# A change to a kernel

A Trainium2 kernel in raw Bass. Each change is traced through the code before it is run; then its result is given, and at the end why.

## The inputs

The reference program's inputs, by name, type and shape:

~~~text
L0_attn_x: float32 [2, 2048, 128]
L0_attn_Wq: float32 [128, 128]
L0_attn_Wk: float32 [128, 128]
L0_attn_Wv: float32 [128, 128]
L0_attn_Wo: float32 [128, 128]
L0_attn_delta: float32 [128]
L0_attn_G1: float32 [128, 64]
L0_attn_G2: float32 [64, 128]
L0_attn_norm_w: float32 [128]
L0_ffn_wqkv: float32 [2, 128, 1536]
L0_ffn_q_scale: float32 [2, 64]
L0_ffn_k_scale: float32 [2, 64]
L0_ffn_wo: float32 [2, 512, 128]
L0_ffn_ln_g: float32 [2, 128]
L0_ffn_ln_b: float32 [2, 128]
L0_ffn_w1: float32 [2, 128, 682]
L0_ffn_b1: float32 [2, 682]
L0_ffn_w2: float32 [2, 341, 128]
L0_ffn_b2: float32 [2, 128]
L0_c: float32 [2, 128]
L0_wmod: float32 [128, 768]
L1_attn_W_A: float32 [16, 128]
L1_attn_W_V: float32 [128, 128]
L1_attn_W_O: float32 [128, 128]
L1_attn_b_O: float32 [128]
L1_ffn_gate_w: float32 [16, 128]
L1_ffn_expert_w: float32 [16, 128, 128]
L1_ffn_expert_b: float32 [16, 128]
L1_c: float32 [2, 128]
L1_wmod: float32 [128, 768]
~~~

## The kernel

This version passes the check below. Parts that the changes do not touch are left out, as marked.

~~~python
from contextlib import ExitStack
import concourse.bass as bass
import numpy as np
from concourse import mybir
F32 = mybir.dt.float32
BF16 = mybir.dt.bfloat16
U32 = mybir.dt.uint32
ALU = mybir.AluOpType
ACT = mybir.ActivationFunctionType
AX_X = mybir.AxisListType.X
P = 128
B, T, E = 2, 2048, 128
NT = T // P
TILES = B * NT
# ... lines 15 to 21 stand in the diff
MAX_EXP = float(np.exp(20.0))
MAX_SIG = 1e18
DEPTH, WH, WD, WIN = 2, 8, 64, 64
INNER = WH * WD
QK_SCALE = 8.0
NEG = -1e30
HID = int(E * 4 * 2 / 3)
HCH = [(0, 128), (128, 128), (256, HID - 256)]
CH, CD = 16, 8
NE = 16
class Steps:
    def __init__(self, sem, *names):
        self.sem, self.names, self.n = sem, names, 0
# ... lines 35 to 39 left out
    def at(self, name, i):
        if isinstance(i, int):
            i = min(i, TILES - 1)
        return (i + self.base + PRIMED) * len(self.names) + self.names.index(name) + 1
def prime(eng, steps):
    for s in steps:
        eng.sem_inc(s.sem, PRIMED * len(s.names))
def pipeline(eng, stages, n=TILES):
    lag = max(k for _, k in stages)
    start = -(-lag // RING) * RING
    for s in range(start):
        for f, k in stages:
            if 0 <= s - k:
                f(s - k, (s - k) % RING)
    with eng.Fori(0, (n - start) // RING) as j:
        for u in range(RING):
            for f, k in stages:
                f(j * RING + (start + u - k), (start + u - k) % RING)
    for s in range(n, n + lag):
        for f, k in stages:
            if s - k < n:
                f(s - k, (s - k) % RING)
def rows_bc(ap, n):
    return ap.unsqueeze(1).broadcast_to([ap.shape[0], n, ap.shape[1]])
# ... lines 64 to 67 left out
class Core:
    def __init__(self, nc, ctx, inp):
        self.nc, self.ctx, self.inp = nc, ctx, inp
        self.psum = ctx.enter_context(nc.psum_tensor("psum", [P, 8, BANK], F32))
        self.bank = [self.psum[:, k, :] for k in range(8)]
# ... lines 73 to 83 left out
    def sem(self, ctx, name):
        return ctx.enter_context(self.nc.semaphore(name))
SA, CA, GA, SB, CB, GB = range(6)
def setup(c):
    nc, inp = c.nc, c.inp
    with ExitStack() as ctx:
# ... lines 90 to 102 left out
        with nc.Block() as block:
            @block.sync
            def _(sp):
                for k, name in enumerate(("L0_c", "L1_c")):
                    sp.dma_start(cT[:, 2 * k:2 * k + 2], inp[name].rearrange("b e -> e b")).then_inc(loaded, 16)
                for k, name in enumerate(("L0_wmod", "L1_wmod")):
# ... lines 109 to 113 left out
            def _(act):
                act.wait_ge(loaded, 16 * (LOADS + 1))
                nc.scalar.activation(ex[:, :], cT[:, :], ACT.Exp, scale=-1.0).then_inc(act_done, 1)
            @block.vector
            def _(dve):
# ... lines 119 to 128 left out
                for r in range(4):
                    dve.wait_ge(pe_done, r + 1)
                    for h, (lo, hi) in enumerate(((0, 512), (512, 768))):
                        nc.vector.tensor_copy(flat[:, r, lo:hi], c.bank[2 * r + h][:, 0:hi - lo]).then_inc(vec, 1)
# ... lines 133 to 150 left out
            def _(pe):
                pe.wait_ge(vec, 5)
                for r in range(4):
                    nc.tensor.matmul(c.bank[2 * r][:, :], lhs[:, r, :], wmod[:, r // 2, 0:512], start=True, stop=True)
                    nc.tensor.matmul(c.bank[2 * r + 1][:, 0:256], lhs[:, r, :], wmod[:, r // 2, 512:768],
# ... lines 156 to 160 left out
        st = sb(f"{tag}_st", [P, TILES, 6])
# ... lines 162 to 192 left out
def modulate(c, eng, st, rows, i, block, shift, scale):
    b = i // NT
    eng.tensor_tensor(rows, rows, c.mod[:, block, b, scale, :], ALU.mult).then_inc(st("scaled"), 1)
    eng.wait_ge(st.sem, st.at("scaled", i))
    eng.tensor_tensor(rows, rows, c.mod[:, block, b, shift, :], ALU.add).then_inc(st("shifted"), 1)
def linear_attention(c):
# ... lines 199 to 202 left out
    with ExitStack() as ctx:
# ... lines 204 to 221 left out
        last = ring("last", 1)
# ... lines 223 to 229 left out
        og, osq, oT = ring("og", E), ring("osq", E), ring("oT", E)
        ms, rr = ring("ms", GH), ring("rr", GH)
        loaded, pre = c.sem(ctx, "la_loaded"), c.sem(ctx, "la_pre")
        st = lambda name, *names: c.steps(ctx, "la_" + name, *names)
        v_norm = st("v_norm", "norm", "scaled", "shifted")
        p_h, a_h = st("p_h", "hT"), st("a_h", "hT")
# ... lines 236 to 255 left out
        p_oT, a_oT = st("p_oT", "oT"), st("a_oT", "oT")
# ... lines 257 to 284 left out
        with nc.Block() as block:
            @block.vector
            def _(dve):
# ... lines 288 to 296 left out
                def keys(i, u):
# ... lines 298 to 301 left out
                    nc.vector.tensor_scalar(last[:, u, :], cum[:, u, P - 1:P], -1.0, None, ALU.mult)\
                      .then_inc(v_kq("last"), 1)
# ... lines 304 to 313 left out
                def scaled(i, u):
# ... lines 315 to 317 left out
                    nc.vector.tensor_tensor(ke[:, u, :, :], dec[:, u, 1:NLEV + 1, :],
                                            rows_bc(kq[:, u, 0, :], NLEV), ALU.mult).then_inc(v_qk("ke"), 1)
# ... lines 320 to 351 left out
                def residual(i, u):
# ... lines 353 to 379 left out
            def _(act):
# ... lines 381 to 388 left out
                def o_columns(i, u):
                    act.wait_ge(p_oT.sem, p_oT.at("oT", i))
                    nc.scalar.activation(oT[:, u, :], tr[:, P:2 * P], ACT.Copy).then_inc(a_oT("oT"), 1)
                def decays(i, u):
                    act.wait_ge(v_kq.sem, v_kq.at("last", i))
                    nc.scalar.activation(dstart[:, u, :], cum[:, u, :], ACT.Exp, scale=-1.0,
                                         bias=reset[:, bass.ds(i, 1)]).then_inc(a_dec("start"), 1)
# ... lines 396 to 404 left out
                def projections(i, u):
                    act.wait_ge(p_proj.sem, p_proj.at("g1", i))
                    nc.scalar.activation(ex[:, u, 0, :], proj[:, 0:P], ACT.Exp, bias=delta[:, 0:1], scale=-1.0)\
                      .then_inc(a_proj("exz"), 1)
                    nc.scalar.activation(ex[:, u, 1, :], proj[:, P:2 * P], ACT.Exp, scale=-1.0)\
# ... lines 410 to 414 left out
                def sigmoids(i, u):
                    act.wait_ge(v_clip.sem, v_clip.at("exy", i))
                    nc.scalar.activation(ln[:, u, :, :], ex[:, u, :, :], ACT.Ln, bias=1.0).then_inc(a_sig("ln"), 1)
                    act.wait_ge(a_sig.sem, a_sig.at("ln", i))
                    nc.scalar.activation(sg[:, u, :, :], ln[:, u, :, :], ACT.Exp, scale=-1.0).then_inc(a_sig("sg"), 1)
                def gate(i, u):
                    act.wait_ge(v_att.sem, v_att.at("clip", i))
                    nc.scalar.activation(lg[:, u, :], eg[:, u, :], ACT.Ln, bias=1.0).then_inc(a_gate("ln"), 1)
                    act.wait_ge(a_gate.sem, a_gate.at("ln", i))
                    nc.scalar.activation(sgate[:, u, :], lg[:, u, :], ACT.Exp, scale=-1.0).then_inc(a_gate("sg"), 1)
                def h_columns(i, u):
                    act.wait_ge(p_h.sem, p_h.at("hT", i))
                    nc.scalar.activation(hT[:, u, :], small[:, 0:P], ACT.Copy).then_inc(a_h("hT"), 1)
                nc.scalar.preload_act_table_set("natural_log_exp_and_others")
                pipeline(act, [(kend_rows, 3), (square, 4), (o_columns, 5), (decays, 2), (projections, 1),
                               (gate, 3), (sigmoids, 1), (h_columns, 0)])
            @block.tensor
            def _(pe):
                def output(i, u):
# ... lines 434 to 437 left out
                    for h in range(GH):
                        m = nc.tensor.matmul(out[:, GD * h:GD * h + GD], attn[:, u, h, :],
                                             v[:, u, GD * h:GD * h + GD], start=False, stop=True,
                                             skip_group_check=True)
# ... lines 442 to 445 left out
                def scores(i, u):
                    pe.wait_ge(v_qk.sem, v_qk.at("ke", i))
                    for k in range(NLEV):
                        pe.wait_ge(v_att.sem, v_att.at("m3" if k < 4 else "m4", i - 1))
                        for h in range(GH):
                            s = slice(GD * h, GD * h + GD)
# ... lines 452 to 457 left out
                    pe.wait_ge(a_oT.sem, a_oT.at("oT", i - 3))
# ... lines 459 to 461 left out
                def o_turn(i, u):
                    pe.wait_ge(a_kend.sem, a_kend.at("eg", i + 2))
                    pe.wait_ge(v_on.sem, v_on.at("on", i))
                    nc.tensor.transpose(tr[:, P:2 * P], og[:, u, :], c.ident[:, :]).then_inc(p_oT("oT"), 1)
                def project(i, u):
                    pe.wait_ge(a_h.sem, a_h.at("hT", i))
# ... lines 468 to 476 left out
                def o_project(i, u):
                    pe.wait_ge(a_oT.sem, a_oT.at("oT", i))
                    pe.wait_ge(a_h.sem, a_h.at("hT", i + 4))
                    nc.tensor.matmul(small[:, 0:P], oT[:, u, :], wog[:, i // NT, :], start=True, stop=True)\
                      .then_inc(p_wo("wo"), 1)
                def h_turn(i, u):
                    pe.wait_ge(v_norm.sem, v_norm.at("shifted", i))
                    pe.wait_ge(v_x.sem, v_x.at("x", i - 5))
                    pe.wait_ge(a_h.sem, a_h.at("hT", i - 1))
                    nc.tensor.transpose(small[:, 0:P], rows[:, u, :], c.ident[:, :]).then_inc(p_h("hT"), 1)
                pipeline(pe, [(output, 4), (scores, 3), (o_turn, 5), (project, 1), (o_project, 5), (h_turn, 0)])
def start_layers(c, y):
    nc = c.nc
    with ExitStack() as ctx:
        v_norm = c.steps(ctx, "sl_norm", "norm", "scaled", "shifted")
        with nc.Block() as block:
# ... lines 493 to 496 left out
            def _(dve):
                dve.wait_ge(v_norm.sem, PRIMED * 3)
# ... lines 499 to 502 left out
def end_layers(c, y):
    nc = c.nc
    with ExitStack() as ctx:
        done = c.sem(ctx, "el_done")
        with nc.Block() as block:
            @block.vector
            def _(dve):
                for b in range(B):
                    t = slice(b * NT, b * NT + NT)
                    nc.vector.tensor_tensor(y[:, t, :], y[:, t, :], rows_bc(c.mod[:, 0, b, GB, :], NT), ALU.mult)\
# ... lines 513 to 515 left out
def windowed_attention(c, y, ctx):
    nc, inp, bk = c.nc, c.inp, c.bank
# ... lines 518 to 520 left out
    tabs = sb("wa_tabs", [P, 4, NT, WD])
    scales = sb("wa_scales", [P, 4, WD])
    bias32 = sb("wa_bias32", [P, 2, P])
    bias = sb("wa_bias", [P, 2, P], BF16)
    identb = sb("wa_identb", [P, P], BF16)
# ... lines 526 to 532 left out
    ss, rn, rq = ring("ss", 2 * WH), ring("rn", 2 * WH), ring("rq", WH)
    qr, kr = ring("qr", INNER), ring("kr", INNER)
    tmp = pair("tmp", 2, INNER)
    qT, kT = pair("qT", WH // 2, P), pair("kT", WH // 2, P)
    kbT = pair("kbT", WH // 2, WIN)
    mx, nb, rs, rrs = (ring(n, WH) for n in ("mx", "nb", "rs", "rrs"))
    pr = pair("p", WH, P)
    pT = pair("pT", 2, WH // 2, P)
    ob, oT = pair("o", INNER), pair("oT", INNER // P, P)
    loaded, pre = c.sem(ctx, "wa_loaded"), c.sem(ctx, "wa_pre")
    st = lambda name, *names: c.steps(ctx, "wa_" + name, *names)
    g_stage = st("g_stage", "rows")
    p_h, a_h = st("p_h", "hT"), st("a_h", "lo", "hi", "carry")
    p_qkv = st("p_qkv", "q", "k", "v")
    a_sq = st("a_sq", "q", "k", "v")
    v_rot = st("v_rot", "q1", "q2", "q3", "k1", "k2", "k3")
    v_ss = st("v_ss", "sum", "clip")
    g_rot = st("g_rot", "q", "pow", "k", "vlo", "vhi")
# ... lines 551 to 559 stand in the diff
    p_oT, a_oT = st("p_oT", "oT"), st("a_oT", "oT")
    p_wo, v_y = st("p_wo", "wo"), st("v_y", "y")
    every = [g_stage, p_h, a_h, p_qkv, a_sq, v_rot, v_ss, g_rot, v_scale, p_turn, a_turn, p_sim, v_max, a_exp,
             p_pT, a_pT, p_pv, v_o, p_oT, a_oT, p_wo, v_y]
    def prepare():
        with nc.Block() as block:
            @block.gpsimd
            def _(gp):
                prime(gp, every)
                nc.gpsimd.memset(kbT[...], 0.0)
# ... lines 570 to 576 left out
            def _(dve):
                nc.vector.tensor_copy(identb[:, :], c.ident[:, :]).then_inc(pre, 1)
                dve.wait_ge(loaded, 32)
                nc.vector.tensor_copy(bias[...], bias32[...]).then_inc(pre, 1)
                dve.wait_ge(pre, 2)
    def load_layer(l):
        n = 10
        with nc.Block() as block:
            @block.sync
            def _(sp):
                li = bass.ds(l, 1)
                sp.dma_start(tabs[...], inp["rotations"]).then_inc(loaded, 16)
                for k, name in enumerate(("L0_ffn_q_scale", "L0_ffn_k_scale")):
                    row = inp[name][li, :]
                    h = WD // 2
                    for dst, lo in ((scales[:, 2 * k, :], 0), (scales[:, 2 * k + 1, 0:h], h),
                                    (scales[:, 2 * k + 1, h:WD], 0)):
                        w = dst.shape[1]
                        sp.dma_start(dst, row[:, lo:lo + w].broadcast_to([P, w])).then_inc(loaded, 16)
# ... lines 596 to 600 left out
            def _(dve):
                dve.wait_ge(loaded, l * (16 * 9) + 16 * 11)
                for k in range(4):
                    nc.vector.tensor_tensor(tabs[:, k, :, :], tabs[:, k, :, :], rows_bc(scales[:, k, :], NT),
                                            ALU.mult).then_inc(pre, 1)
                dve.wait_ge(pre, 4 * l + 6)
                dve.nop(nofuse=True)
    def run(l):
        for s in every:
            s.base = l * TILES
        q_bank, k_bank, v_bank, hw_bank, turn_bank, even, odd, o_bank = bk
        heads = lambda ap: ap.rearrange("p (h d) -> p h d", d=WD)
        with nc.Block() as block:
# ... lines 614 to 620 stand in the diff
                    gp.wait_ge(g_rot.sem, g_rot.at("vhi", i - 1))
                    gp.wait_ge(v_rot.sem, v_rot.at("q3", i))
                    nc.gpsimd.tensor_tensor(qr[:, u, :], qr[:, u, :], tmp[:, u % 2, 0, :], ALU.add)\
                      .then_inc(g_rot("q"), 1)
                    gp.wait_ge(v_ss.sem, v_ss.at("clip", i))
                    nc.gpsimd.tensor_tensor(rn[:, u, :], ss[:, u, :], c.minus_half[:, 0:2 * WH], ALU.pow)\
                      .then_inc(g_rot("pow"), 1)
                    gp.wait_ge(v_rot.sem, v_rot.at("k3", i))
                    nc.gpsimd.tensor_tensor(kr[:, u, :], kr[:, u, :], tmp[:, u % 2, 1, :], ALU.add)\
                      .then_inc(g_rot("k"), 1)
                    gp.wait_ge(a_sq.sem, a_sq.at("v", i))
                    gp.wait_ge(g_rot.sem, g_rot.at("k", i))
# ... lines 633 to 641 stand in the diff
                    for k, (name, bank, dst) in enumerate((("q", q_bank, qr), ("k", k_bank, kr))):
                        src, out, cross = heads(bank), heads(dst[:, u, :]), heads(tmp[:, u % 2, k, :])
                        cos, sin = tabs[:, 2 * k, i % NT, :], tabs[:, 2 * k + 1, i % NT, :]
                        h = WD // 2
                        dve.wait_ge(a_sq.sem, a_sq.at(name, i))
                        nc.vector.tensor_tensor(out, src, rows_bc(cos, WH), ALU.mult).then_inc(v_rot(name + "1"), 1)
                        nc.vector.tensor_tensor(cross[:, :, 0:h], src[:, :, h:WD], rows_bc(sin[:, 0:h], WH),
                                                ALU.mult).then_inc(v_rot(name + "2"), 1)
                        nc.vector.tensor_tensor(cross[:, :, h:WD], src[:, :, 0:h], rows_bc(sin[:, h:WD], WH),
                                                ALU.mult).then_inc(v_rot(name + "3"), 1)
                def norms(i, u):
                    nc.vector.tensor_reduce(ss[:, u, :], sq[:, u % 2, :, :].rearrange("p a (h d) -> p (a h) d", d=WD),
                                            AX_X, ALU.add).then_inc(v_ss("sum"), 1)
                    dve.wait_ge(v_ss.sem, v_ss.at("sum", i))
                    nc.vector.tensor_scalar_max(ss[:, u, :], ss[:, u, :], 1e-24).then_inc(v_ss("clip"), 1)
                def scale(i, u):
                    dve.wait_ge(g_rot.sem, g_rot.at("pow", i))
                    nc.vector.tensor_scalar(rq[:, u, :], rn[:, u, 0:WH], QK_SCALE, None, ALU.mult)\
                      .then_inc(v_scale("rq"), 1)
                    dve.wait_ge(g_rot.sem, g_rot.at("k", i))
                    kh = heads(kr[:, u, :])
# ... lines 663 to 676 stand in the diff
                    dve.wait_ge(v_o.sem, v_o.at("rrs", i))
                    dve.wait_ge(p_pv.sem, p_pv.at("o", i))
                    nc.vector.tensor_tensor(heads(ob[:, u % 2, :]), heads(o_bank), cols_bc(rrs[:, u, :], WD), ALU.mult)\
                      .then_inc(v_o("o"), 1)
# ... lines 681 to 687 stand in the diff
                    act.wait_ge(p_oT.sem, p_oT.at("oT", i))
                    nc.scalar.activation(oT[:, u % 2, :, :].rearrange("p c t -> p (c t)"), turn_bank, ACT.Copy)\
                      .then_inc(a_oT("oT"), 1)
                def squares(i, u):
                    for k, (name, bank) in enumerate((("q", q_bank), ("k", k_bank))):
                        act.wait_ge(p_qkv.sem, p_qkv.at(name, i))
                        nc.scalar.activation(sq[:, u % 2, k, :], bank, ACT.Square).then_inc(a_sq(name), 1)
                    act.wait_ge(p_qkv.sem, p_qkv.at("v", i))
                    nc.scalar.activation(ks[:, u, :], v_bank, ACT.Copy).then_inc(a_sq("v"), 1)
                def turned(name, dst):
                    def f(i, u):
                        act.wait_ge(p_turn.sem, p_turn.at(name, i))
                        nc.scalar.activation(dst[:, u % 2, :, :].rearrange("p c t -> p (c t)"), turn_bank, ACT.Copy)\
                          .then_inc(a_turn(name), 1)
                        if name == "kT":
                            last = turn_bank.rearrange("p (c t) -> p c t", t=P)[:, :, WIN:P]
                            nc.scalar.activation(kbT[:, (u + 1) % 2, :, :], last, ACT.Copy,
                                                 scale=keep[:, bass.ds(i + 1, 1)]).then_inc(a_turn("kbT"), 1)
                    return f
                def p_columns(i, u):
                    for r, (name, bank) in enumerate((("even", even), ("odd", odd))):
                        act.wait_ge(p_pT.sem, p_pT.at(name, i))
                        nc.scalar.activation(pT[:, u % 2, r, :, :].rearrange("p c t -> p (c t)"), bank, ACT.Copy)\
                          .then_inc(a_pT(name), 1)
                def h_columns(i, u):
                    h = E // 2
                    act.wait_ge(p_h.sem, p_h.at("hT", i))
                    nc.scalar.activation(hT[0:h, u, 0:P], hw_bank[0:h, 0:P], ACT.Copy).then_inc(a_h("lo"), 1)
                    nc.scalar.activation(hT[h:P, u, 1:P + 1], hw_bank[h:P, 0:P], ACT.Copy).then_inc(a_h("hi"), 1)
                    act.wait_ge(a_h.sem, a_h.at("hi", i - 1))
# ... lines 718 to 737 stand in the diff
                    m.then_inc(p_oT("oT"), 1)
                def qkv(i, u):
                    pe.wait_ge(a_h.sem, a_h.at("carry", i))
                    for k, (name, bank) in enumerate((("q", q_bank), ("k", k_bank), ("v", v_bank))):
                        if name == "v":
                            pe.wait_ge(a_sq.sem, a_sq.at("v", i - 1))
                        else:
                            pe.wait_ge(v_rot.sem, v_rot.at(name + "3", i - 1))
                        nc.tensor.matmul(bank, hT[:, u, 0:P], wqkv[:, INNER * k:INNER * k + INNER], start=True,
# ... lines 747 to 753 stand in the diff
                                             stop=k == n - 1)
# ... lines 755 to 768 stand in the diff
                        m.then_inc(p_pT(name), 1)
                def turn_k(i, u):
                    pe.wait_ge(v_scale.sem, v_scale.at("k", i))
                    pe.wait_ge(a_turn.sem, a_turn.at("qT", i))
                    for k in range(WH // 2):
                        m = nc.tensor.transpose(turn_bank[:, P * k:P * k + P], kr[:, u, P * k:P * k + P],
                                                c.ident[:, :])
                    m.then_inc(p_turn("kT"), 1)
                def values(i, u):
                    pe.wait_ge(a_pT.sem, a_pT.at("odd", i))
                    pe.wait_ge(v_o.sem, v_o.at("o", i - 1))
                    pe.wait_ge(g_rot.sem, g_rot.at("vlo", i))
                    for h in range(WH):
                        p, d = pT[:, u % 2, h % 2, h // 2, :], slice(WD * h, WD * h + WD)
                        nc.tensor.matmul(o_bank[0:WIN, d], p[:, 0:WIN], vm[:, u, d], start=True, stop=True)
                        m = nc.tensor.matmul(o_bank[WIN:P, d], p[:, WIN:P], ks[:, u, d], start=True, stop=True)
# ... lines 785 to 812 stand in the diff
    sb = c.sb(ctx)
    w1 = sb("ml_w1", [P, 2 * HID])
    w2 = sb("ml_w2", [P, len(HCH), E])
    b1 = sb("ml_b1", [P, 2, len(HCH)])
    lng = sb("ml_ln", [P, 2])
    keep = sb("ml_keep", [P, TILES + 1])
    ring = lambda name, *shape: sb("ml_" + name, [P, RING, *shape])
    rows, hT, hn, hnT = ring("rows", E), ring("hT", P + 1), ring("hn", E), ring("hnT", P)
# ... lines 821 to 823 left out
    st = lambda name, *names: c.steps(ctx, "ml_" + name, *names)
    g_stage = st("g_stage", "rows")
    p_h, a_h = st("p_h", "hT"), st("a_h", "lo", "hi", "carry")
# ... lines 827 to 833 left out
    v_mul = st("v_mul", "m0", "m1", "m2")
    p_down, v_y = st("p_down", "y"), st("v_y", "y")
    every = [g_stage, p_h, a_h, p_back, v_ln, g_ln, v_hn, p_hn, a_hn, p_up, a_gelu, v_mul, p_down, v_y]
# ... lines 837 to 848 left out
    def load_layer(l):
        with nc.Block() as block:
            @block.sync
            def _(sp):
# ... lines 853 to 856 left out
                for k, (lo, w) in enumerate(HCH):
                    sp.dma_start(w2[0:w, k, :], w2d[lo:lo + w, :]).then_inc(loaded, 16)
                    for g in range(2):
                        sp.dma_start(b1[0:w, g, k:k + 1], b1d[g * HID + lo:g * HID + lo + w, :]).then_inc(loaded, 16)
# ... lines 861 to 865 left out
    def run(l):
# ... lines 867 to 869 left out
        with nc.Block() as block:
            @block.gpsimd
            def _(gp):
                def stage(i, u):
# ... lines 874 to 879 left out
                pipeline(gp, [(stage, 0), (inverse_std, 1)])
            @block.vector
            def _(dve):
# ... lines 883 to 895 left out
                def multiply(i, u):
                    dve.wait_ge(p_up.sem, p_up.at("a", i))
                    for k, (_, w) in enumerate(HCH):
# ... lines 899 to 902 left out
                def residual(i, u):
                    dve.wait_ge(p_down.sem, p_down.at("y", i))
                    nc.vector.tensor_tensor(y[:, i, :], y[:, i, :], y_bank[:, 0:E], ALU.add).then_inc(v_y("y"), 1)
                pipeline(dve, [(statistics, 1), (residual, 3), (multiply, 2), (normalize, 1)])
            @block.scalar
            def _(act):
                def h_columns(i, u):
                    h = E // 2
                    act.wait_ge(p_h.sem, p_h.at("hT", i))
                    nc.scalar.activation(hT[0:h, u, 0:P], h_bank[0:h, 0:P], ACT.Copy).then_inc(a_h("lo"), 1)
                    nc.scalar.activation(hT[h:P, u, 1:P + 1], h_bank[h:P, 0:P], ACT.Copy).then_inc(a_h("hi"), 1)
                    act.wait_ge(a_h.sem, a_h.at("hi", i - 1))
                    nc.scalar.activation(hT[h:P, u, 0:1], hT[h:P, (u - 1) % RING, P:P + 1], ACT.Copy,
                                         scale=keep[h:P, bass.ds(i, 1)]).then_inc(a_h("carry"), 1)
                def hn_columns(i, u):
                    act.wait_ge(p_hn.sem, p_hn.at("hnT", i))
                    nc.scalar.activation(hnT[:, u, :], hn_bank[:, 0:P], ACT.Identity, scale=lng[:, 0:1],
                                         bias=lng[:, 1:2]).then_inc(a_hn("hnT"), 1)
                def gelu(i, u):
                    act.wait_ge(p_up.sem, p_up.at("g", i))
                    for k, (_, w) in enumerate(HCH):
                        nc.scalar.activation(gl[0:w, u, k, :], g_bank[0:w, P * k:P * k + P], ACT.Gelu,
                                             bias=b1[0:w, 1, k:k + 1]).then_inc(a_gelu(f"g{k}"), 1)
                nc.scalar.preload_act_table_set("gelu_and_others")
                pipeline(act, [(hn_columns, 2), (h_columns, 0), (gelu, 2)])
            @block.tensor
            def _(pe):
# ... lines 930 to 933 left out
                def down(i, u):
                    pe.wait_ge(v_mul.sem, v_mul.at("m2", i))
                    pe.wait_ge(v_y.sem, v_y.at("y", i - 1))
                    for k, (_, w) in enumerate(HCH):
# ... lines 938 to 941 left out
                def turn_back(i, u):
                    pe.wait_ge(a_h.sem, a_h.at("carry", i))
                    pe.wait_ge(v_hn.sem, v_hn.at("hn", i - 1))
                    nc.tensor.transpose(back_bank[:, 0:P], hT[:, u, 0:P], c.ident[:, :]).then_inc(p_back("h"), 1)
                def turn_h(i, u):
                    pe.wait_ge(g_stage.sem, g_stage.at("rows", i))
                    pe.wait_ge(a_h.sem, a_h.at("carry", i - 1))
                    nc.tensor.transpose(h_bank[:, 0:P], rows[:, u, :], c.ident[:, :]).then_inc(p_h("hT"), 1)
                def up(i, u):
                    pe.wait_ge(a_hn.sem, a_hn.at("hnT", i))
                    for name, bank, off in (("g", g_bank, HID), ("a", a_bank, 0)):
# ... lines 953 to 956 left out
                        for k, (lo, w) in enumerate(HCH):
                            m = nc.tensor.matmul(bank[0:w, P * k:P * k + P], w1[:, off + lo:off + lo + w],
# ... lines 959 to 962 left out
def causal_convolution(c):
    nc, inp, bk = c.nc, c.inp, c.bank
    PAIRS = B * CH
    with ExitStack() as ctx:
# ... lines 967 to 977 left out
        rows, hT, orow, oT = (ring(n, w) for n, w in (("rows", P), ("hT", 2 * P), ("orow", P), ("oT", P)))
        toep = ring("toep", T)
        zpad = nc.dram_tensor("cv_zpad", (PAIRS, P + T), F32).ap()
        loaded, turned, evac = c.sem(ctx, "cv_loaded"), c.sem(ctx, "cv_turned"), c.sem(ctx, "cv_evac")
        pre, vec, spread = c.sem(ctx, "cv_pre"), c.sem(ctx, "cv_vec"), c.sem(ctx, "cv_spread")
        expo = c.sem(ctx, "cv_exp")
        st = lambda name, *names: c.steps(ctx, "cv_" + name, *names)
        v_norm = st("v_norm", "norm", "scaled", "shifted")
        p_h, a_h = st("p_h", "hT"), st("a_h", "hT")
        p_zv, a_zv = st("p_zv", "z", "v"), st("a_zv", "z", "v")
        p_conv, v_conv = st("p_conv", "o"), st("v_conv", "o")
        g_o, p_oT, a_oT, p_wo = st("g_o", "rows"), st("p_oT", "oT"), st("a_oT", "oT"), st("p_wo", "wo")
        v_x = st("v_x", "bias", "x")
        toep_in = [c.sem(ctx, f"cv_toep_in{u}") for u in range(RING)]
        with nc.Block() as block:
# ... lines 993 to 1004 left out
            def _(pe):
# ... lines 1006 to 1008 left out
                nc.tensor.transpose(bk[0][:, 2 * P:2 * P + CH], w_in[0:CH, 2, :], c.ident[0:CH, 0:CH])\
                  .then_inc(turned, 1)
            @block.vector
            def _(dve):
                dve.wait_ge(turned, 1)
# ... lines 1014 to 1021 left out
        with nc.Block() as block:
# ... lines 1023 to 1031 left out
            def _(pe):
                def turn_h(i, u):
                    pe.wait_ge(v_norm.sem, v_norm.at("shifted", i))
                    pe.wait_ge(a_h.sem, a_h.at("hT", i - 1))
# ... lines 1036 to 1038 left out
                def project(i, u):
                    pe.wait_ge(a_h.sem, a_h.at("hT", i))
# ... lines 1041 to 1047 left out
            def _(act):
                def h_columns(i, u):
                    act.wait_ge(p_h.sem, p_h.at("hT", i))
                    nc.scalar.activation(hT[:, u, :], bk[0][:, 0:2 * P], ACT.Copy).then_inc(a_h("hT"), 1)
                def outputs(i, u):
                    act.wait_ge(p_zv.sem, p_zv.at("v", i))
                    zflat = zs[:, :, :].rearrange("h b t -> h (b t)")
                    nc.scalar.activation(zflat[:, bass.ds(i * P, P)], bk[1][0:CH, 0:P], ACT.Copy,
                                         scale=float(CD ** -0.5)).then_inc(a_zv("z"), 1)
# ... lines 1057 to 1083 left out
        with nc.Block() as block:
# ... lines 1085 to 1093 left out
            def _(pe):
                def convolve(s, u):
# ... lines 1096 to 1098 left out
                    for m in range(NT):
                        v = vall[:, bass.ds(b * NT, NT - m), bass.ds(h * CD, CD)]
                        mm = nc.tensor.matmul(bk[u % 2][:, CD * m:P].rearrange("p (n d) -> p n d", d=CD),
                                              toep[:, u, P * m:P * m + P], v, start=m == 0, stop=True,
                                              skip_group_check=True)
# ... lines 1104 to 1114 left out
        with nc.Block() as block:
            @block.gpsimd
            def _(gp):
                def stage(i, u):
                    gp.wait_ge(p_oT.sem, p_oT.at("oT", i - RING))
# ... lines 1120 to 1123 left out
            def _(pe):
                def turn_o(i, u):
                    pe.wait_ge(g_o.sem, g_o.at("rows", i))
                    pe.wait_ge(a_oT.sem, a_oT.at("oT", i - 1))
                    nc.tensor.transpose(bk[0][:, 0:P], orow[:, u, :], c.ident[:, :]).then_inc(p_oT("oT"), 1)
                def project(i, u):
                    pe.wait_ge(a_oT.sem, a_oT.at("oT", i))
# ... lines 1131 to 1135 left out
            def _(act):
                def o_columns(i, u):
                    act.wait_ge(p_oT.sem, p_oT.at("oT", i))
                    nc.scalar.activation(oT[:, u, :], bk[0][:, 0:P], ACT.Copy).then_inc(a_oT("oT"), 1)
                pipeline(act, [(o_columns, 0)])
            @block.vector
            def _(dve):
                def residual(i, u):
                    x = c.x[:, i, :]
                    nc.vector.tensor_tensor(x, x, bog[:, i // NT, :], ALU.add).then_inc(v_x("bias"), 1)
                    dve.wait_ge(v_x.sem, v_x.at("bias", i))
# ... lines 1147 to 1149 left out
def experts(c, out_ap):
    nc, inp, bk = c.nc, c.inp, c.bank
    with ExitStack() as ctx:
# ... lines 1153 to 1167 left out
        loaded, turned, pre = c.sem(ctx, "ex_loaded"), c.sem(ctx, "ex_turned"), c.sem(ctx, "ex_pre")
        copied, moved, stored = c.sem(ctx, "ex_copied"), c.sem(ctx, "ex_moved"), c.sem(ctx, "ex_stored")
        st = lambda name, *names: c.steps(ctx, "ex_" + name, *names)
        v_norm, g_norm = st("v_norm", "norm"), st("g_norm", "scaled", "shifted")
        p_h, a_h = st("p_h", "hT"), st("a_h", "hT")
        p_gate = st("p_gate", "logits")
        v_max, a_exp = st("v_max", "max", "neg"), st("a_exp", "exp")
# ... lines 1175 to 1180 left out
        with nc.Block() as block:
# ... lines 1182 to 1208 left out
            def _(pe):
                pe.wait_ge(loaded, 64)
                for e in range(NE):
                    m = nc.tensor.transpose(bk[e // 4][:, P * (e % 4):P * (e % 4) + P], w_in[:, e, :], c.ident[:, :])
                    if e % 4 == 3:
                        m.then_inc(turned, 1)
                nc.tensor.transpose(bk[4][:, 0:NE], gate_in[...], c.ident[0:NE, 0:NE]).then_inc(turned, 1)
            @block.scalar
            def _(act):
                for k in range(NE // 4):
                    act.wait_ge(turned, k + 1)
                    nc.scalar.activation(wT[:, BANK * k:BANK * k + BANK], bk[k], ACT.Copy).then_inc(copied, 1)
                act.wait_ge(turned, NE // 4 + 1)
                nc.scalar.activation(gateT[...], bk[4][:, 0:NE], ACT.Copy).then_inc(copied, 1)
        h_bank, gate_bank = bk[6], bk[7]
        with nc.Block() as block:
            @block.vector
            def _(dve):
# ... lines 1227 to 1229 left out
                def gate_max(i, u):
                    dve.wait_ge(p_gate.sem, p_gate.at("logits", i))
                    nc.vector.tensor_reduce(zmax[:, u, :], gate_bank[:, 0:NE], AX_X, ALU.max)\
                      .then_inc(v_max("max"), 1)
                    dve.wait_ge(v_max.sem, v_max.at("max", i))
                    nc.vector.tensor_scalar(zneg[:, u, :], zmax[:, u, :], -1.0, None, ALU.mult)\
                      .then_inc(v_max("neg"), 1)
                def choose(i, u):
                    def after(name):
                        dve.wait_ge(v_top.sem, v_top.at(name, i))
                    dve.wait_ge(a_exp.sem, a_exp.at("exp", i))
# ... lines 1241 to 1262 left out
                def relu(i, u):
                    dve.wait_ge(v_top.sem, v_top.at("w", i))
                    dve.wait_ge(v_out.sem, v_out.at("sum", i - 2))
                    for k in range(2):
                        dve.wait_ge(p_up.sem, p_up.at(f"bank{k}", i))
# ... lines 1268 to 1279 left out
            def _(gp):
# ... lines 1281 to 1283 left out
                def residual(i, u):
# ... lines 1285 to 1292 left out
            def _(pe):
                def turn_h(i, u):
                    pe.wait_ge(g_norm.sem, g_norm.at("shifted", i))
                    pe.wait_ge(a_h.sem, a_h.at("hT", i - 1))
                    nc.tensor.transpose(h_bank[:, 0:P], rows[:, u, :], c.ident[:, :]).then_inc(p_h("hT"), 1)
                def gate(i, u):
                    pe.wait_ge(a_h.sem, a_h.at("hT", i))
                    pe.wait_ge(a_exp.sem, a_exp.at("exp", i - 1))
                    nc.tensor.matmul(gate_bank[:, 0:NE], hT[:, u, :], gateT[:, :], start=True, stop=True)\
                      .then_inc(p_gate("logits"), 1)
                def up(i, u):
                    readers = [(v_relu, "y0"), (v_relu, "y1"), (a_relu, "e11"), (a_relu, "e15")]
                    for k, (reader, name) in enumerate(readers):
# ... lines 1306 to 1308 left out
                        nc.tensor.matmul(bk[k], hT[:, u, :], wT[:, BANK * k:BANK * k + BANK], start=False,
                                         stop=True).then_inc(p_up(f"bank{k}"), 1)
                pipeline(pe, [(turn_h, 1), (gate, 2), (up, 3)])
            @block.scalar
            def _(act):
                def h_columns(i, u):
                    act.wait_ge(p_h.sem, p_h.at("hT", i))
                    nc.scalar.activation(hT[:, u, :], h_bank[:, 0:P], ACT.Copy).then_inc(a_h("hT"), 1)
                def gate_exp(i, u):
                    act.wait_ge(v_max.sem, v_max.at("neg", i))
                    nc.scalar.activation(prob[:, u, :], gate_bank[:, 0:NE], ACT.Exp, bias=zneg[:, u, :],
                                         accum_out=zsum[:, u, :]).then_inc(a_exp("exp"), 1)
                def relu(i, u):
                    act.wait_ge(v_top.sem, v_top.at("w", i))
                    act.wait_ge(v_out.sem, v_out.at("sum", i - 2))
                    for e in range(NE // 2, NE):
                        act.wait_ge(p_up.sem, p_up.at(f"bank{e // 4}", i))
                        nc.scalar.activation(yw[:, u % 2, e, :], bk[e // 4][:, P * (e % 4):P * (e % 4) + P], ACT.Relu,
                                             scale=w[:, u, e:e + 1]).then_inc(a_relu(f"e{e}"), 1)
# ... lines 1328 to 1383 left out
def shape_constants():
# ... lines 1385 to 1395 left out
    own, before, none = np.where(k <= q, 0.0, NEG), np.where(k >= q, 0.0, NEG), np.full((WIN, WIN), NEG)
    tile = np.block([[own, before], [before, own]])
    first = np.block([[own, none], [before, own]])
    bias = np.stack([first, tile], 1).astype(np.float32)
# ... lines 1400 to 1404 left out
    scale = base[None, :] ** ((t - T // 2) / f32(WIN // 2))[:, None].astype(np.float64)
# ... lines 1406 to 1431 left out
~~~

## The check

Each version is built for the chip and then run in the instruction-level simulator with its race detector on. The run must end, and the outputs must be finite and agree with the reference within bounds. A version can fail by a data race, a semaphore race, a deadlock, NaN or inf, wrong values, a read of memory that it has not written, or a refusal by the build. The simulator fills memory that was never written with NaN and refuses most reads of bytes that still belong to an earlier tile.

## Change 1, to the kernel above

~~~diff
--- before.py
+++ after.py
@@ -15,7 +15,7 @@
 BANK = 512
 LN_EPS = 1e-5
 RING = 4
-PRIMED = 6
+PRIMED = 8
 GH, GD = 2, 64
 HALVES = (4, 8, 16, 32, 64)
 NLEV = len(HALVES)
@@ -551,9 +551,9 @@
     v_scale = st("v_scale", "rq", "k")
     p_turn = st("p_turn", "qT", "kT")
     a_turn = st("a_turn", "qT", "kT", "kbT")
-    p_sim = st("p_sim", "s")
-    v_max = st("v_max", "m0", "m1", "nb")
-    a_exp = st("a_exp", *[f"e{h}" for h in range(WH)])
+    p_sim = st("p_sim", "even", "odd")
+    v_max = st("v_max", "m0", "m1", "nb0", "nb1")
+    a_exp = st("a_exp", *[f"e{h}" for h in (*range(0, WH, 2), *range(1, WH, 2))])
     p_pT, a_pT = st("p_pT", "even", "odd"), st("a_pT", "even", "odd")
     p_pv = st("p_pv", "o")
     v_o = st("v_o", "rrs", "o")
@@ -614,7 +614,7 @@
             @block.gpsimd
             def _(gp):
                 def stage(i, u):
-                    gp.wait_ge(g_rot.sem, g_rot.at("vhi", i - 2))
+                    gp.wait_ge(g_rot.sem, g_rot.at("vhi", i - 4))
                     gp.nop(nofuse=True)
                     nc.gpsimd.tensor_copy(rows[:, u, :], y[:, i, :]).then_inc(g_stage("rows"), 1)
                 def rotate(i, u):
@@ -633,9 +633,10 @@
                     gp.nop(nofuse=True)
                     nc.gpsimd.tensor_copy(vm[0:WIN, u, :], ks[0:WIN, u, :]).then_inc(g_rot("vlo"), 1)
                     gp.wait_ge(g_rot.sem, g_rot.at("vlo", i))
+                    gp.wait_ge(p_pv.sem, p_pv.at("o", i - 3))
                     gp.nop(nofuse=True)
                     nc.gpsimd.tensor_copy(vm[WIN:P, (u + 1) % RING, :], ks[WIN:P, u, :]).then_inc(g_rot("vhi"), 1)
-                pipeline(gp, [(stage, 0), (rotate, 1)])
+                pipeline(gp, [(stage, 0), (rotate, 3)])
             @block.vector
             def _(dve):
                 def rotate(i, u):
@@ -663,14 +664,17 @@
                     nc.vector.tensor_tensor(kh, kh, cols_bc(rn[:, u, WH:2 * WH], WD), ALU.mult)\
                       .then_inc(v_scale("k"), 1)
                 def row_max(i, u):
-                    dve.wait_ge(p_sim.sem, p_sim.at("s", i))
                     m = mx[:, u, :].rearrange("p (h r) -> p r h", r=2)
-                    for r, bank in enumerate((even, odd)):
+                    for r, (name, bank) in enumerate((("even", even), ("odd", odd))):
+                        dve.wait_ge(p_sim.sem, p_sim.at(name, i))
                         nc.vector.tensor_reduce(m[:, r, :], bank.rearrange("p (h k) -> p h k", k=P), AX_X, ALU.max)\
                           .then_inc(v_max(f"m{r}"), 1)
-                    dve.wait_ge(v_max.sem, v_max.at("m1", i))
-                    nc.vector.scalar_tensor_tensor(out=nb[:, u, :], in0=mx[:, u, :], scalar=-1.0, in1=rq[:, u, :],
-                                                   op0=ALU.mult, op1=ALU.mult).then_inc(v_max("nb"), 1)
+                    by_parity = lambda t: t[:, u, :].rearrange("p (h r) -> p r h", r=2)
+                    for r in range(2):
+                        dve.wait_ge(v_max.sem, v_max.at(f"m{r}", i))
+                        nc.vector.scalar_tensor_tensor(out=by_parity(nb)[:, r, :], in0=m[:, r, :], scalar=-1.0,
+                                                       in1=by_parity(rq)[:, r, :], op0=ALU.mult,
+                                                       op1=ALU.mult).then_inc(v_max(f"nb{r}"), 1)
                 def output(i, u):
                     dve.wait_ge(a_exp.sem, a_exp.at(f"e{WH - 1}", i))
                     nc.vector.reciprocal(rrs[:, u, :], rs[:, u, :]).then_inc(v_o("rrs"), 1)
@@ -681,7 +685,7 @@
                 def residual(i, u):
                     dve.wait_ge(p_wo.sem, p_wo.at("wo", i))
                     nc.vector.tensor_tensor(y[:, i, :], y[:, i, :], hw_bank[:, 0:E], ALU.add).then_inc(v_y("y"), 1)
-                pipeline(dve, [(rotate, 1), (residual, 4), (norms, 1), (output, 3), (scale, 1), (row_max, 2)])
+                pipeline(dve, [(row_max, 5), (scale, 4), (rotate, 2), (norms, 2), (output, 6), (residual, 7)])
             @block.scalar
             def _(act):
                 def o_columns(i, u):
@@ -718,20 +722,20 @@
                     nc.scalar.activation(hT[h:P, u, 0:1], hT[h:P, (u - 1) % RING, P:P + 1], ACT.Copy,
                                          scale=keep[h:P, bass.ds(i, 1)]).then_inc(a_h("carry"), 1)
                 def exps(i, u):
-                    act.wait_ge(v_max.sem, v_max.at("nb", i))
-                    for h in range(WH):
+                    for h in (*range(0, WH, 2), *range(1, WH, 2)):
                         bank = (even, odd)[h % 2]
+                        act.wait_ge(v_max.sem, v_max.at(f"nb{h % 2}", i))
                         nc.scalar.activation(pr[:, u % 2, h, :], bank[:, P * (h // 2):P * (h // 2) + P], ACT.Exp,
                                              bias=nb[:, u, h:h + 1], scale=rq[:, u, h:h + 1],
                                              accum_out=rs[:, u, h:h + 1]).then_inc(a_exp(f"e{h}"), 1)
                 nc.scalar.preload_act_table_set("natural_log_exp_and_others")
-                pipeline(act, [(o_columns, 4), (squares, 1), (turned("qT", qT), 2), (p_columns, 3),
-                               (turned("kT", kT), 2), (h_columns, 0), (exps, 2)])
+                pipeline(act, [(exps, 5), (turned("qT", qT), 4), (squares, 2), (turned("kT", kT), 4),
+                               (p_columns, 5), (h_columns, 1), (o_columns, 7)])
             @block.tensor
             def _(pe):
                 def turn_o(i, u):
                     pe.wait_ge(v_o.sem, v_o.at("o", i))
-                    pe.wait_ge(a_turn.sem, a_turn.at("kbT", i + 1))
+                    pe.wait_ge(a_turn.sem, a_turn.at("kbT", i + 3))
                     for k in range(INNER // P):
                         m = nc.tensor.transpose(turn_bank[:, P * k:P * k + P], ob[:, u % 2, P * k:P * k + P],
                                                 c.ident[:, :])
@@ -747,7 +751,7 @@
                                          stop=True).then_inc(p_qkv(name), 1)
                 def project(i, u):
                     pe.wait_ge(a_oT.sem, a_oT.at("oT", i))
-                    pe.wait_ge(a_h.sem, a_h.at("carry", i + 3))
+                    pe.wait_ge(a_h.sem, a_h.at("carry", i + 6))
                     n = INNER // P
                     for k in range(n):
                         m = nc.tensor.matmul(hw_bank[:, 0:E], oT[:, u % 2, k, :], wo[:, k, :], start=k == 0,
@@ -755,14 +759,15 @@
                     m.then_inc(p_wo("wo"), 1)
                 def turn_q(i, u):
                     pe.wait_ge(g_rot.sem, g_rot.at("q", i))
-                    pe.wait_ge(a_oT.sem, a_oT.at("oT", i - 2))
+                    pe.wait_ge(a_turn.sem, a_turn.at("kbT", i - 1))
+                    pe.wait_ge(a_oT.sem, a_oT.at("oT", i - 4))
                     for k in range(WH // 2):
                         m = nc.tensor.transpose(turn_bank[:, P * k:P * k + P], qr[:, u, P * k:P * k + P],
                                                 c.ident[:, :])
                     m.then_inc(p_turn("qT"), 1)
                 def turn_p(i, u):
-                    pe.wait_ge(a_exp.sem, a_exp.at(f"e{WH - 1}", i))
                     for r, (name, bank) in enumerate((("even", even), ("odd", odd))):
+                        pe.wait_ge(a_exp.sem, a_exp.at(f"e{WH - 2 + r}", i))
                         for k in range(WH // 2):
                             m = nc.tensor.transpose(bank[:, P * k:P * k + P], pr[:, u % 2, 2 * k + r, :],
                                                     c.ident[:, :])
@@ -785,28 +790,29 @@
                     m.then_inc(p_pv("o"), 1)
                 def turn_h(i, u):
                     pe.wait_ge(g_stage.sem, g_stage.at("rows", i))
-                    pe.wait_ge(v_y.sem, v_y.at("y", i - 4))
+                    pe.wait_ge(v_y.sem, v_y.at("y", i - 7))
                     pe.wait_ge(a_h.sem, a_h.at("carry", i - 1))
                     nc.tensor.transpose(hw_bank[:, 0:P], rows[:, u, :], c.ident[:, :]).then_inc(p_h("hT"), 1)
                 def scores(i, u):
                     pe.wait_ge(a_turn.sem, a_turn.at("kT", i))
-                    pe.wait_ge(a_pT.sem, a_pT.at("odd", i - 1))
                     lo, hi = slice(0, WIN), slice(WIN, P)
                     n = WH // 2
-                    for bank in (even, odd):
-                        nc.tensor.matmul(bank.rearrange("p (h k) -> p h k", k=P), identb[:, :],
-                                         rows_bc(bias[:, (i % NT + NT - 1) // NT, :], n), start=True, stop=False, skip_group_check=True)
-                    for h in range(WH):
-                        bank = (even, odd)[h % 2].rearrange("p (h k) -> p h k", k=P)[:, h // 2, :]
-                        s = slice(WD * (h % 2), WD * (h % 2) + WD)
-                        q, k, kb = qT[s, u % 2, h // 2, :], kT[s, u % 2, h // 2, :], kbT[s, u % 2, h // 2, :]
-                        last = h >= WH - 2
-                        for dst, a, b in ((bank[:, lo], q, k[:, lo]), (bank[hi, hi], q[:, hi], k[:, hi]),
-                                          (bank[lo, hi], q[:, lo], kb)):
-                            m = nc.tensor.matmul(dst, a, b, start=False, stop=last, skip_group_check=True)
-                    m.then_inc(p_sim("s"), 1)
-                pipeline(pe, [(turn_o, 4), (qkv, 1), (project, 4), (turn_q, 2), (turn_p, 3), (turn_k, 2),
-                              (values, 3), (turn_h, 0), (scores, 2)])
+                    for r, (name, bank) in enumerate((("even", even), ("odd", odd))):
+                        pe.wait_ge(a_pT.sem, a_pT.at(name, i - 1))
+                        heads_of = bank.rearrange("p (h k) -> p h k", k=P)
+                        nc.tensor.matmul(heads_of, identb[:, :], rows_bc(bias[:, (i % NT + NT - 1) // NT, :], n),
+                                         start=True, stop=False, skip_group_check=True)
+                        s = slice(WD * r, WD * r + WD)
+                        for h in range(n):
+                            dst, q, k, kb = heads_of[:, h, :], qT[s, u % 2, h, :], kT[s, u % 2, h, :], \
+                                kbT[s, u % 2, h, :]
+                            for out, a, b in ((dst[:, lo], q, k[:, lo]), (dst[hi, hi], q[:, hi], k[:, hi]),
+                                              (dst[lo, hi], q[:, lo], kb)):
+                                m = nc.tensor.matmul(out, a, b, start=False, stop=h == n - 1,
+                                                     skip_group_check=True)
+                        m.then_inc(p_sim(name), 1)
+                pipeline(pe, [(turn_q, 4), (qkv, 2), (turn_k, 4), (turn_p, 5), (turn_h, 1), (turn_o, 7),
+                              (values, 5), (project, 7), (scores, 4)])
     return prepare, load_layer, run
 def gated_mlp(c, y, ctx):
     nc, inp, bk = c.nc, c.inp, c.bank
~~~

### Trace

1. The hunks, in order.
- `PRIMED` goes from 6 to 8. It touches every primed semaphore and `at`.
- `p_sim` becomes even/odd, `v_max` gets nb0/nb1, and the `a_exp` names are listed even heads first.
- gpsimd: `stage` waits on `vhi` of i-4, the upper copy into `vm` gains a `p_pv` wait at i-3, and `rotate` has lag 3.
- vector: `row_max` is split by parity, and the pipeline order and lags are new.
- scalar: `exps` is split by parity, with new order and lags.
- tensor: `turn_o`, `project`, `turn_q`, `turn_p`, `turn_h` and `scores` have new waits; order and lags are new. Banks touched by these six are hw_bank, turn_bank, even and odd.

2. Priming. The deepest look-back is `v_y.at("y", i - 7)`: at i=0, base 0, it is (-7+8)*1+0+1 = 2, and priming gives 8. `prime` and the visible wait `PRIMED * 3` both follow the constant. In `a_exp`, e6 has index 3 and e7 index 7, which match the issue order. Names and counts agree.

3. Schedule. Lag 7 gives start = 8; (32-8)/4 = 6 loop trips of four, then s = 32..38. At step s:
- PE: turn_q(s-4), qkv(s-2), turn_k(s-4), turn_p(s-5), turn_h(s-1), turn_o(s-7), values(s-5), project(s-7), scores(s-4).
- ACT: exps(s-5), qT(s-4), squares(s-2), kT(s-4), p_columns(s-5), h_columns(s-1), o_columns(s-7).
- DVE: row_max(s-5), scale(s-4), rotate(s-2), norms(s-2), output(s-6), residual(s-7).
- GpSimd: stage(s), rotate(s-3).

4. Can this deadlock? Take s=20. PE turn_q(16) needs `g_rot` q(16), from gpsimd step 19, and kbT(15), from ACT step 19. turn_k(16) needs DVE scale(16), which needs gpsimd step 19, and ACT qT(16), which follows turn_q(16). turn_p(15) needs exps(15), after row_max(15), after scores(15) at PE step 19. values(15) needs p_columns(15) and output(14); output(14) needs values(14) at PE step 19, and lies behind rotate(18), which needs squares(18) after qkv(18), the second PE stage. project(13) needs o_columns(13) and carry(19), both fed by earlier PE stages of step 20. gpsimd rotate(17), in its step 20, needs values(14) of PE step 19. No cycle.

5. Is `tmp[:, u % 2]` overwritten while gpsimd reads it? DVE rotate(i) runs at step i+2, where `scale` runs first on tile i-2 and executes `dve.wait_ge(g_rot.sem, g_rot.at("k", i))`. So k(i-2), the last reader of that slot, is done. Closed.

6. `sq` slot: squares(i) waits for qkv(i), which waits for `v_rot` q3(i-1); norms(i-2) precedes rotate(i-1) on DVE, and its wait on "sum" has passed. `ks` slot: squares(i) follows stage(i), which waits vhi(i-4), and values(i-4) is at PE step i+1, ahead of qkv(i). The upper half of `vm` slot i+1 was last read by values(i-3), at PE step i+2 after qkv(i); the new `p_pv.at("o", i - 3)` covers exactly that. `qr` and `kr` are read by turn_q(i-4) and turn_k(i-4) at PE step i, ahead of qkv(i). These all close.

7. Two-deep buffers. `kbT[(i+1)%2]` was read by scores(i-1) at PE step i+3; kT(i) is evacuated after turn_k(i), step i+4. `ob`: output(i) waits values(i) at PE step i+5, and turn_o(i-2) stands just before it in that step. `pr`, `pT`, `oT`, `qT` and `kT` have their last reader two PE steps or more earlier. By the Trainium skill, matmuls complete in program order, so a PE increment covers earlier PE reads.

8. even/odd. exps(even) waits nb0, which follows both reductions in DVE's queue, and m0 is itself waited on. turn_p(even) waits e6, then writes even, while ACT reads odd: another bank. scores waits a_pT of each bank. Each bank gets its own `start=True` matmul, covering all 512 columns, and the rest accumulate. The count per bank is one bias plus 12 products. `row_max` reads `rq` after p_sim(i), which follows v_scale k(i). Strided views are of legal form. Closed.

9. turn_bank. turn_o(s-7) waits kbT(s-4); turn_q at the next step waits oT(s-7), written there as i-4. In the tail, s=36 has no turn_q; turn_o(29) is still behind project(28), whose `a_oT.at("oT", i)` has seen the bank read. Closed in the tail too.

10. hw_bank in the loop. Order is turn_h(s-1), h_columns, project(s-7) after `a_h.at("carry", i + 6)`, residual(s-7), then turn_h(s) after `v_y.at("y", i - 7)` = y(s-7). That wait in turn_h is the only wait on `v_y`; `project` has only the oT and carry waits. What orders project after the preceding residual when turn_h has ended? turn_h's last tile is 31, at s=32.

11. s=33: project(26) against residual(25), DVE step 32. Its own chain is oT(26), turn_o(26), v_o o(26); output(26) is DVE step 32, one stage ahead of residual(25), so this proves nothing. But turn_p(28), earlier in PE step 33, waits exps(28), hence row_max(28) at DVE step 33, behind residual(25). The same holds through s=36, where turn_p(31) needs row_max(31) at DVE step 36, behind residual(28).

12. s=37: the PE has only turn_o(30) and project(30). turn_o(30) waits `v_o.at("o", 30)`, made by output(30) at DVE step 36, and kbT clamped to 31. project(30) waits oT(30) and carry clamped to 31. residual(29), the read `hw_bank[:, 0:E]`, stands in DVE step 36 after output(30). No PE wait from there on reaches anything behind residual(29): values(31) waited only on output(30), and o_columns waits only on PE. So project(30) may write hw_bank[:, 0:128] while residual(29) reads it. s=38 repeats it: project(31) against residual(30), behind output(31) in DVE step 37.

13. Did the former order have this hole? DVE ran `(rotate, 1), (residual, 4), (norms, 1), (output, 3)`: residual(i-1) came before output(i) in one step, so v_o o(i) covered it. The new list puts `(output, 6)` before `(residual, 7)` and removes that cover. Typical timing may well let residual(29) finish during turn_o(30) and o_columns(30), but no semaphore says so. The Trainium skill's PSUM page asks for semaphore guards by bank × quadrant, since TensorE writing a bank that VectorE reads is a collision.

14. Weighing. One fault was found: the unordered write of hw_bank by project(30) and project(31) against the reads of residual(29) and residual(30), present in each layer's tail. The missing order exists on every schedule, though the actual overlap is only possible. Values would probably come out right; a detector that judges by semaphore order should report it. Deadlock and the other buffers close. The forecast is a data race on the PSUM bank hw_bank.

Verdict before the run: it fails with a data race (chance of passing: 12 in 100).

### Result

The version failed with a data race.

~~~text
PsumBankConflict: PSUM bank conflict (core 0): PE WRITE(psum) and the earlier DVE READ(psum) both use PSUM bank 3, partitions 0-31, and nothing orders them: the earlier instruction is DVE instruction #1556 and engine PE is only synchronized with DVE instructions through #1555.
Prior Instruction I-4402 : DVE TensorTensor wait:S[wa_p_wo]>=R[DVE_tmp_4192] out=[dt.float32@y_rows_set+3712:[[4096, 128], [1, 128]]] in=[dt.float32@y_rows_set+3712:[[4096, 128], [1, 128]], dt.float32@psum_set+1536:[[4096, 128], [1, 128]]] op=AluOpType.add  update:S[wa_v_y]++1
Current Instruction I-6999 :  PE Matmult wait:S[wa_a_h]>=R[PE_tmp_6574] out=[dt.float32@psum_set+1536:[[4096, 128], [1, 128]]] in=[dt.float32@wa_wo_set:[[512, 128], [1, 128]], dt.float32@wa_oT_set:[[1024, 128], [1, 128]]] start_tensor_calc=True stop_tensor_calc=False tile_size=(128, 128) tile_position=(0, 0) 
~~~

## Trying a fix

Step 12 found this fault. PE I-6999 is `project`'s first product into `hw_bank`, bank 3; DVE I-4402 is the preceding `residual`, #1556. PE knows DVE only through #1555, the `output` multiply. `project` must wait for `v_y` of tile i-1.

~~~diff
--- before.py
+++ after.py
@@ -753,4 +753,5 @@
                     pe.wait_ge(a_oT.sem, a_oT.at("oT", i))
                     pe.wait_ge(a_h.sem, a_h.at("carry", i + 6))
+                    pe.wait_ge(v_y.sem, v_y.at("y", i - 1))
                     n = INNER // P
                     for k in range(n):
~~~

The wait puts every `project` write behind the preceding `residual` read, in the tail too. In the loop, `turn_h(s-1)` already waits for that same y(s-8), so no new cycle arises; in the tail, `residual(i-1)` needs only `project(i-1)` and earlier DVE work. Tile 0 asks for 8 at base 0, which priming supplies. The other buffers appear closed, so the remaining risk is a second race that this one hid. Chance of passing: 90 in 100.

The patched version passed the check.

The pass confirms the missing order between `residual` and the next `project`; the patched version was not run on a chip. The patch cures it: up to s=36 the order already held, so only project(30) and project(31) gain order, and just the tail overlap is given up. The change stays whole. The same wait in `turn_o` would also serve, since residual(i-1) needs only project(i-1), which precedes it on the PE, and earlier DVE work.

## Why change 1 failed

The deciding rule is the check's ordering test: accesses by two engines to the same bank and the same partitions, as here to bank 3, partitions 0-31, must be ordered by a semaphore chain. The Trainium skill's PSUM page likewise asks for guards by bank × quadrant, since such a meeting raises PSUM_COLLISION and can spoil the read. Before the change, `(residual, 4)` stood before `(output, 3)`, so o(i) implied residual(i-1). A chip has the same missing order; whether the four transposes and the ACT copy in between always hide it is not run.

The trace in hindsight. Step 12 decided it, with step 13 naming the lost cover; the message shows the same bank, and its `y_rows_set+3712` is 29·128, hence tile 29.

One statement in step 12 is false: "No PE wait from there on reaches anything behind residual(29)". turn_o(31), at s=38, waits o(31), made in DVE step 37 and so behind residual(29) of step 36. It comes after project(30), so the finding stands.

Step 11's claim that s=33 to 36 are covered agrees with the message naming tile 29 rather than 25. Step 14's "Values would probably come out right" is a guess, not run. The pass of the patched version bears out, for the check, that the orders traced in steps 4 to 9 are closed.

To carry over. When a change reorders stages on one engine, look for orders that held only because a buffer's or bank's last access came before the instruction whose signal another engine waits for, and test the pipeline's tail, where waits carried by stages that have already ended no longer help.
